# A change to a kernel

A Trainium2 kernel in raw Bass for eight cores. Each change is traced through the code before it is run; then its result is given, and at the end why.

## The inputs

The reference program's inputs, by name, type and shape, before any split over the cores:

~~~text
L0_attn_x: float32 [4, 4096, 1024]
L0_attn_qW: float32 [4, 256, 256]
L0_attn_qb: float32 [4, 256]
L0_attn_kW: float32 [4, 256, 256]
L0_attn_kb: float32 [4, 256]
L0_attn_vW: float32 [4, 256, 256]
L0_attn_vb: float32 [4, 256]
L0_attn_oW: float32 [4, 256, 256]
L0_attn_ob: float32 [4, 256]
L0_attn_J: float32 [1024]
L0_ffn_weight: float32 [1024, 1024]
L0_ffn_bias: float32 [1024]
L1_attn_Wq: float32 [1024, 1024]
L1_attn_bq: float32 [1024]
L1_attn_Wk: float32 [1024, 128]
L1_attn_bk: float32 [128]
L1_attn_Wv: float32 [1024, 128]
L1_attn_bv: float32 [128]
L1_attn_Wo: float32 [1024, 1024]
L1_attn_bo: float32 [1024]
L1_ffn_W_r: float32 [1024, 1024]
L1_ffn_W_k: float32 [1024, 1024]
L1_ffn_W_v: float32 [1024, 1024]
L1_ffn_mu_r: float32 [1024]
L1_ffn_mu_k: float32 [1024]
~~~

## The kernel

This version passes the check below. Parts that the changes do not touch are left out, as marked.

~~~python
import numpy as np
import ml_dtypes
import contextlib
import concourse.bass as bass
import concourse.mybir as mybir
from concourse.bass_utils import run_bass_kernel_spmd
F32 = mybir.dt.float32
BF16 = mybir.dt.bfloat16
F32R = mybir.dt.float32r
I32 = mybir.dt.int32
AF = mybir.ActivationFunctionType
ALU = mybir.AluOpType
AX = mybir.AxisListType
MAGIC = float(np.float32(1.5 * 2 ** 23))
D = 1024
SEQ = 4096
SPAN = 2176
NSL = SPAN // 128
QUAT_TAB = {
    (0, 0): (0, 1), (0, 1): (1, -1), (0, 2): (2, -1), (0, 3): (3, -1),
    (1, 0): (1, 1), (1, 1): (0, 1), (1, 2): (3, -1), (1, 3): (2, 1),
    (2, 0): (2, 1), (2, 1): (3, 1), (2, 2): (0, 1), (2, 3): (1, -1),
    (3, 0): (3, 1), (3, 1): (2, -1), (3, 2): (1, 1), (3, 3): (0, 1),
}
BIAS_SGN = np.array([[1, -1, -1, -1], [1, 1, 1, -1], [1, -1, 1, 1], [1, 1, -1, 1]],
                    np.float32)
TILES = [(2048, 128), (0, 512), (512, 512), (1024, 512), (1536, 512)]
NT = len(TILES)
STEPS = [(T, c, s) for T, (a, w) in enumerate(TILES) for c in range(8) for s in range(32 * w // 512)]
NST = len(STEPS)
SPP = [32 * w // 512 for a, w in TILES]
BASE = [sum(8 * SPP[t] for t in range(T)) for T in range(NT + 1)]
RING = 6
def q_tile(i):
    return (i + 1) % NT
def a_units():
    out = []
    for i in range(8):
        out += [("k", i, 0), ("k", i, 1), ("v", i, 0), ("v", i, 1)]
        if i < NT:
            out += [("q", i, 0), ("q", i, 1)]
    return out
def b_plan():
    plan = {e: {} for e in ("pe", "dve", "act", "pool", "sp")}
    def put(e, it, *what):
        plan[e].setdefault(it, []).append(what)
    def chunk(T, j, o, z, b):
        put("pool", o, "xb", T, j)
        for i in range(8):
# ... lines 50 to 69 left out
    B = BASE[1] + 134
# ... lines 71 to 78 left out
    for T in range(2, NT):
        B = BASE[T]
# ... lines 81 to 85 left out
    L = NT - 1
    B = BASE[L]
# ... lines 88 to 91 left out
    E = NST + 8
# ... lines 93 to 97 left out
    def prep(i, at):
        for n, e in enumerate(at):
            put("pe", e, "pre", *i, n)
            put("dve" if n == 1 else "act", e + 0.5, "prev", *i, n)
# ... lines 102 to 124 left out
    prep((1, -1), [E + 40 + 2.1 * n for n in range(10)])
    prep((2, -1), [E + 62.1 + 1.8 * n for n in range(10)])
    for j in range(4):
        e = E + 80 + 5 * j
        put("pe", e, "yt", L, j)
        put("act", e + 0.4, "yte", L, j)
        prep((3, j), [e + 0.5 + 0.45 * n for n in range(10)])
    for e in plan:
        plan[e] = {it: plan[e][it] for it in sorted(plan[e])}
    return plan
PAIR_AT = {"s": 0.0, "mx": 0.4, "ex": 1.38, "tp": 2.22, "pt": 2.93}
HALF_AT = {"pv": (10.29, 10.12), "na": (11.35, 10.59), "o": (13.86, 14.07), "z3": (14.17, 14.65),
           "r": (20.53, 19.33), "sga": (20.92, 21.67), "k": (22.42, 22.64), "relu": (23.77, 23.78),
           "sq": (24.72, 26.66), "v": (25.96, 24.89), "u": (25.64, 24.58)}
CHUNK_AT = {"resl": 4.9, "res": 6.08, "at": 11.44, "ate": 12.72, "st3": 14.91, "r3": 15.7, "n3": 15.16,
            "xt": 15.24, "xte": 16.27, "mix": 21.45, "sg1": 22.91, "sg2": 25.29, "z4": 29.48, "st4": 32.47,
            "r4": 34.6, "n4": 38.02, "st": 33.83}
ENGINE = {"pe": ("s", "tp", "pv", "at", "o", "xt", "r", "k", "v"),
          "dve": ("mx", "na", "z3", "st3", "n3", "u", "st4", "n4"),
          "act": ("ex", "ate", "r3", "xte", "sga", "sg1", "sg2", "relu", "r4"),
          "pool": ("resl", "res", "mix", "sq", "z4"), "sp": ("st",)}
def c_plan():
    plan = {}
    for e, names in ENGINE.items():
        seq = []
        for t in range(NSL):
            for name in names:
                if name in PAIR_AT:
                    seq += [(8 * t + p + PAIR_AT[name], name, t, p) for p in range(8)]
                elif name in HALF_AT:
                    seq += [(8 * t + HALF_AT[name][nh], name, t, nh) for nh in (0, 1)]
                else:
                    seq.append((8 * t + CHUNK_AT[name], name, t))
            seq += [(8 * t + p + PAIR_AT["pt"], "pt", t, p) for p in range(8) if e == ("act" if p % 2 else "dve")]
        plan[e] = [w[1:] for w in sorted(seq)]
    return plan
class Counts:
    def __init__(self, nc, stack, known):
        self.nc, self.stack, self.known = nc, stack, known
        self.handles, self.n, self.value = {}, {}, {}
    def handle(self, sem):
        if sem not in self.handles:
            self.handles[sem] = self.stack.enter_context(self.nc.semaphore("S_" + sem))
            self.n[sem] = 0
        return self.handles[sem]
    def up(self, sem, *key, by=1):
        h = self.handle(sem)
        self.n[sem] += by
        self.value[(sem,) + key] = self.n[sem]
        return h, by
    def at(self, sem, *key):
        if self.known and (sem,) + key not in self.known:
            raise KeyError((sem,) + key)
        return self.handle(sem), self.known.get((sem,) + key, 1)
def build_program(known):
    nc = bass.Bass("TRN2", target_bir_lowering=False)
    def din(name, shape, dt=F32):
        return nc.dram_tensor(name, shape, dt, kind="ExternalInput").ap()
    XF = din("XF", [D, SEQ])
    XST = din("XST", [SPAN, D])
    QW = din("QW", [4, 256, 256]); QB4 = din("QB4", [128, 8])
    KW = din("KW", [4, 256, 256]); KB4 = din("KB4", [128, 8])
    VW = din("VW", [4, 256, 256]); VBI = din("VBI", [1, D])
    OW = din("OW", [4, 256, 256]); OBI = din("OBI", [1, D])
    JV = din("JV", [128, 8])
    FW = din("FW", [D, D]); FB = din("FB", [1, D])
# ... lines 191 to 194 left out
    WRT = din("WRT", [D, D]); WKT = din("WKT", [D, D]); WVT = din("WVT", [D, D])
    MUR = din("MUR", [128, 8]); MUK = din("MUK", [128, 8])
    BANDM = din("BANDM", [128, 384], BF16)
    IDENT = din("IDENT", [128, 128])
    QD = nc.dram_tensor("QD", [8, 128, SPAN], BF16, kind="Internal").ap()
    WOD = nc.dram_tensor("WOD", [128, 8 * D], BF16, kind="Internal").ap()
    FWD = nc.dram_tensor("FWD", [128, 8 * D], BF16, kind="Internal").ap()
    OBD = nc.dram_tensor("OBD", [1, D], F32, kind="Internal").ap()
    Y2SP = nc.dram_tensor("Y2SP", [SPAN, D], BF16, kind="Internal").ap()
    YOUT = nc.dram_tensor("YOUT", [SPAN, D], F32, kind="ExternalOutput").ap()
    stack = contextlib.ExitStack()
    with (
        nc.sbuf_tensor("TY2", [128, 18496], F32) as TY2t,
        nc.sbuf_tensor("TY3", [128, 18944], F32) as TY3t,
        nc.sbuf_tensor("TE", [128, 20480], BF16) as TEt,
        nc.sbuf_tensor("TX", [128, 5120], F32) as TXt,
        nc.sbuf_tensor("BIASB", [128, 64], F32) as BIASB_t,
        nc.sbuf_tensor("SMALL", [128, 192], F32) as SMALL_t,
        nc.sbuf_tensor("IDB", [128, 128], BF16) as IDB_t,
        nc.psum_tensor("PALL", [128, 4096], F32) as PALL_t,
        stack,
        nc.Block() as block,
    ):
        C = Counts(nc, stack, known)
        up, at = C.up, C.at
        TY2 = TY2t.ap(); TY3 = TY3t.ap(); TE = TEt.ap(); TX = TXt.ap()
        BIASB = BIASB_t.ap(); SMALL = SMALL_t.ap(); PALL = PALL_t.ap(); IDB = IDB_t.ap()
        def bview(t, byte_off, cols):
            return t.bitcast(BF16)[:, byte_off // 2:byte_off // 2 + cols]
        def fview(t, byte_off, cols):
            return t.bitcast(F32)[:, byte_off // 4:byte_off // 4 + cols]
        def PB(b, a, n, dt=None):
            if dt is not None:
                return PALL.bitcast(dt)[:, 1024 * b + a: 1024 * b + a + n]
            return PALL[:, 512 * b + a: 512 * b + a + n]
        def KB(c, a, n, p0=0, np_=128):
            return TY3.bitcast(BF16)[p0:p0 + np_, c * SEQ + a:c * SEQ + a + n]
        def VB(sub, a, n):
            return TY2.bitcast(BF16)[:, sub * D + a:sub * D + a + n]
        ONEB = bview(TY2, 65536, 64)
        ECOL = BIASB[:, 62:63]
        def KTB(sgn, w, ih, half):
            a = (0 if sgn > 0 else 2048) + (w * 2 + ih) * 256 + half * 128
            return bview(TE, 24576, 4096)[:, a:a + 128]
        def QTB(sgn, w, ih, half):
            a = (0 if sgn > 0 else 2048) + (w * 2 + ih) * 256 + half * 128
            return bview(TE, 32768, 4096)[:, a:a + 128]
        VWB = bview(TE, 0, 8 * D)
        VPOS = bview(TY2, 61440, 2048)
        OPOS = bview(TY2, 57344, 2048)
        def OSTG(comp):
            return bview(TY2, 40960 + comp * 4096, 2048)
        VBST = fview(TY2, 36864, 1024)
        OBST = fview(TY2, 32768, 1024)
        OBROW = fview(TY2, 28672, 1024)
        def XA(p, c, a, n):
            if p == 0:
                return bview(TE, 16384, 4096)[:, c * 512 + a:c * 512 + a + n]
            return bview(TY3, 65536, 4096)[:, c * 512 + a:c * 512 + a + n]
        def SQ(h, j, n):
            return TX[:, h * 2048 + j * 512:h * 2048 + j * 512 + n]
        VBB = TX[:, 4096:5120]
        ONEF = TX[:, 0:128]
        def QS(h, j, n):
            return bview(TY2, 65792 + h * 4096, 2048)[:, j * 512:j * 512 + n]
        WB = bview(TE, 0, 8 * D)
        def EXPS(m):
            return bview(TE, 16384, RING * 1024)[:, (m % RING) * 1024:(m % RING + 1) * 1024]
        OBB = fview(TE, 28672, 1024)
        def QB(c, a, n, p0=0, np_=128):
            return TE[p0:p0 + np_, 16384 + c * 512 + a:16384 + c * 512 + a + n]
        def Z(j):
            return TX[:, (j % 4) * 1024:(j % 4 + 1) * 1024]
        FBB = TX[:, 4096:5120]
        def ATT(T, c):
            k = (8 * T + c - 8) % 10 * 512 if T else 4096 + 128 * c
            return bview(TY3, 65536, 5120)[:, k:k + TILES[T][1]]
        TQ = fview(TY2, 65792, 512)
        MQ = fview(TY2, 67840, 512)
        XD = bview(TY2, 69888, 1024)
        XDT = bview(TY2, 71936, 1024)
        def Y2O(T, j):
            return XD if T < NT - 1 else bview(TY2, 51200 + 2048 * j, 1024)
        def TEV(T):
            return "teva" if T == NT - 1 else "tev"
        FWB = bview(TY2, 34816, 8 * D)
        def WFF(T):
            return WB if T < NT - 1 else FWB
        W1QB = bview(TY3, 0, 8 * D)
        W1KB = bview(TY3, 16384, D)
        W1VB = bview(TY3, 18432, D)
        XLAST = bview(TY3, 20480, D)
        B1VB = fview(TY3, 22528, 128)
        def X2(i, ic, a, n):
            t = bview(TY3, 24576 + 8192 * i, 4096) if i < 4 else XLAST
            w = 512 if i < 4 else 128
            return t[:, ic * w + a:ic * w + a + n]
        def K1(a, n, p0=0, np_=128):
            return TY3.bitcast(BF16)[p0:p0 + np_, 28672 + a:28672 + a + n]
        def V1(kc, n=1):
            return bview(TE, 32768 + kc * 256, n * 128)
        def Q1(c, a, n, p0=0, np_=128):
            return TY2.bitcast(BF16)[p0:p0 + np_, c * SPAN + a:c * SPAN + a + n]
        W1OB = bview(TE, 0, 8 * D)
        WRB = bview(TY2, 34816, 8 * D)
        WKB = bview(TE, 16384, 8 * D)
        WVB = bview(TY3, 0, 8 * D)
        def PT(t, p):
            return bview(TY2, 51200 + ((8 * t + p) % 9) * 1536, 768)
        def PX(t, p):
            return bview(TY3, 24576 + (p % 4) * 1536, 768)
        def Z3(t):
            return fview(TY3, 30720 + (t % 2) * 4096, D)
        def X3(t):
            return bview(TY3, 38912 + (t % 4) * 2048, D)
        def Z4(t):
            return fview(TY3, 47104 + (t % 2) * 4096, D)
        ATM1 = bview(TY3, 55296, D)
        B1BB, EX, RL, DF, MF = (fview(TX, 4096 * k, D) for k in range(5))
        XK, SG, KA, AT1 = (bview(TY2, 65792 + 2048 * k, D) for k in range(4))
        def X3T(t):
            return bview(TY3, 65536 + (t % 2) * 2064, 1032).rearrange("p (c x) -> p c x", x=129)
        XR = bview(TY3, 69664, D)
        BAND = bview(TY3, 71712, 384)
        def EDGES(hh):
            return bview(TY3, 71712 + 128 * hh, 512).rearrange("p (x c) -> p x c", c=256)[64 * hh:64 * hh + 64, :, 0:64]
        MU = fview(TY3, 72480, 16)
        def DEN(t, a, n):
            return SMALL[:, (t % 2) * 16 + a:(t % 2) * 16 + a + n]
        def NEGM(t, a, n):
            return SMALL[:, 32 + (t % 2) * 16 + a:32 + (t % 2) * 16 + a + n]
        UNITS = a_units()
        NU = len(UNITS)
        UIDX = {u: i for i, u in enumerate(UNITS)}
        BP = b_plan()
        PREP = [(i, -1, oc) for i in (4, 0, 1, 2) for oc in range(10)]
        for j in range(4):
            PREP += [(NT - 1, j, "yt")] + [(3, j, oc) for oc in range(10)]
        pbank = {w: n % 4 for n, w in enumerate(PREP)}
        def part_of(i, j):
            return (0, TILES[q_tile(i)][1]) if j < 0 else (128 * j, 128)
        def readout(w):
            return ("yte",) + w[:2] if w[2] == "yt" else ("prevv" if w[2] == 1 else "prev",) + w
        CP = c_plan()
        tbank = {w: n % 2 for n, w in enumerate(w for w in CP["pe"] if w[0] in ("tp", "at", "xt"))}
        LASTB = (NT - 1, TILES[-1][1] // 128 - 1)
        def prev_chunk(T, j):
            if T == "w":
                return ("w", j - 1) if j else None
            if j:
                return (T, j - 1)
            return (T - 1, TILES[T - 1][1] // 128 - 1) if T else ("w", 7)
        @block.sync
        def _(y):
            y.dma_start(out=SMALL[:, 0:8], in_=JV).then_inc(*up("jload", by=16))
            y.dma_start(out=SMALL[:, 8:16], in_=KB4).then_inc(*up("kb4", by=16))
            y.dma_start(out=VBST, in_=VBI.broadcast_to([128, D])).then_inc(*up("vbst", by=16))
            y.dma_start(out=SMALL[:, 16:24], in_=QB4).then_inc(*up("qb4", by=16))
            y.dma_start(out=OBST, in_=OBI.broadcast_to([128, D])).then_inc(*up("obst", by=16))
            for comp in range(4):
                y.wait_ge(*at("ostg", comp))
# ... lines 356 to 365 left out
            def q_load(T, c):
                a, w = TILES[T]
                y.dma_start(out=QB(c, 0, w), in_=QD[c, :, a:a + w]).then_inc(*up("ql%d" % c, T, by=16))
# ... lines 369 to 379 left out
            def beside(it):
                for name, *k in BP["sp"].get(it, ()):
                    if name == "fw":
                        if k[0] >= 4:
                            y.wait_ge(*at("quant", "w", k[0] - 4))
                        y.dma_start(out=Z(k[0]), in_=FW[128 * k[0]:128 * k[0] + 128, :]
                                    ).then_inc(*up("zl%d" % (k[0] % 4), "w", k[0], by=16))
                    elif name == "fwst":
                        y.wait_ge(*at("tev", "w", 7))
                        y.dma_start(out=FWD, in_=WB).then_inc(*up("fwst", by=16))
                    elif name == "wld":
                        T, which = k
                        y.wait_ge(*at("fwst"))
                        if which == "o":
                            y.wait_ge(*at("wost"))
                            if T:
                                y.wait_ge(*at("fmm", T - 1, TILES[T - 1][1] // 128 - 1, 1))
                            y.dma_start(out=WB, in_=WOD).then_inc(*up("wld", T, which, by=16))
                        else:
                            y.wait_ge(*(at("omm", T, TILES[T][1] // 128 - 1, 1) if T < NT - 1 else at("pv", NST - 1)))
                            y.dma_start(out=WFF(T), in_=FWD).then_inc(*up("wld", T, which, by=16))
                    elif name == "xld":
                        T, j = k
                        if T > 1 or T == 1 and j == 0:
                            y.wait_ge(*at("y2sp", T - 1, j))
                        else:
                            y.wait_ge(*at("quant", "w", 4 + j))
                        r0 = TILES[T][0] + 128 * j
                        y.dma_start(out=Z(j), in_=XST[r0:r0 + 128, :]).then_inc(*up("zl%d" % j, T, j, by=16))
                    elif name == "y2":
                        T, j = k
                        r0 = TILES[T][0] + 128 * j
                        y.wait_ge(*at("n2", T, j))
                        y.dma_start(out=Y2SP[r0:r0 + 128, :], in_=Y2O(T, j)).then_inc(*up("y2sp", T, j, by=16))
                    elif name == "x2":
                        i, = k
                        a, w = TILES[q_tile(i)]
                        y.wait_ge(*at("y2sp", q_tile(i), w // 128 - 1))
                        y.wait_ge(*at("sc", BASE[4] + (4 + i if i < 4 else 3) * SPP[4] - 1))
                        y.dma_start_transpose((bview(TY3, 24576 + 8192 * i, 4096) if i < 4 else XLAST
                                               ).rearrange("p (c n) -> p c n", n=w), Y2SP[a:a + w, :]
                                              ).then_inc(*up("x2_%d" % i, by=16))
# ... lines 422 to 441 left out
        def _(g):
            def table(dst, W_ap, sem):
                g.dma_start(out=dst.rearrange("p (w h c) -> p w h c", h=2, c=256),
                            in_=W_ap.rearrange("w (h p) c -> p w h c", p=128)).then_inc(*up(sem, by=16))
            def x_load(i):
                src = XF[:, 512 * i:512 * i + 512].rearrange("(c p) n -> p c n", p=128)
                dst = (bview(TE, 16384, 4096) if i % 2 == 0 else bview(TY3, 65536, 4096)
                       ).rearrange("p (c n) -> p c n", n=512)
                if i >= 2:
                    kind = ("q" if i - 2 < NT else "v", i - 2, 1)
                    g.wait_ge(*at("amm", UIDX[kind], 3))
                for c in range(0, 8, 4):
                    g.dma_start(out=dst[:, c:c + 4, :], in_=src[:, c:c + 4, :]).then_inc(*up("x%d" % (i % 2), i, by=16))
# ... lines 455 to 475 left out
            def weight(dst, W_ap, sem):
                g.dma_start(out=dst.rearrange("p (c n) -> p c n", c=8), in_=W_ap.rearrange("(c p) n -> p c n", p=128)
                            ).then_inc(*up(sem, by=16))
            def beside(it):
                for name, *k in BP["pool"].get(it, ()):
                    if name == "xb":
                        T, j = k
                        g.wait_ge(*at("obb"))
                        g.wait_ge(*at("zl%d" % j, T, j))
                        g.tensor_tensor(Z(j), Z(j), OBB, ALU.add).then_inc(*up("xb", T, j))
                    elif name == "xf":
                        T, j = k
                        g.wait_ge(*at("fbb"))
                        g.wait_ge(*at("quant", T, j))
                        g.tensor_tensor(Z(j), Z(j), FBB, ALU.add).then_inc(*up("xf", T, j))
                    elif name == "w1qkv":
                        g.wait_ge(*at("sc", BASE[4] + 2 * SPP[4] - 1))
                        weight(W1QB, W1Q, "w1q")
                        g.wait_ge(*at("sc", BASE[4] + 3 * SPP[4] - 1))
                        weight(W1KB, W1K, "w1k")
                        weight(W1VB, W1V, "w1v")
                        g.dma_start(out=B1VB, in_=B1V.broadcast_to([128, 128])).then_inc(*up("b1v", by=16))
                    elif name == "w1o":
                        g.wait_ge(*at("omm", NT - 1, 3, 1))
                        weight(W1OB, W1O, "w1o")
                    elif name == "wk":
                        g.wait_ge(*at("pv", NST - 1))
                        g.wait_ge(*at("xb", NT - 1, 3))
                        weight(WKB, WKT, "wk")
                    else:
                        g.wait_ge(*at("fmm", NT - 1, 3, 1))
                        weight(WRB, WRT, "wr")
            for it in BP["pool"]:
                beside(it)
            g.wait_ge(*at("y2sp", *LASTB))
            g.wait_ge(*at("pre", *PREP[-1]))
            weight(WVB, WVT, "wv")
            g.memset(X3T(1)[:, :, 128:129], 0.0).then_inc(*up("x3zero"))
            for name, t, *k in CP["pool"]:
                if name == "resl":
                    if t >= 2:
                        g.wait_ge(*at("n3", t - 2))
                    else:
                        g.wait_ge(*at("pre", *PREP[-1]))
                    g.dma_start(out=Z3(t), in_=Y2SP[128 * t:128 * t + 128, :]).then_inc(*up("resl%d" % (t % 2), t, by=16))
                elif name == "res":
                    g.wait_ge(*at("b1o"))
                    g.wait_ge(*at("resl%d" % (t % 2), t))
                    g.tensor_tensor(Z3(t), Z3(t), B1BB, ALU.add).then_inc(*up("res", t))
                elif name == "mix":
                    new, old = X3T(t)[:, :, 1:129], X3T(t)[:, :, 0:128]
                    d3, m3 = (f.rearrange("p (c x) -> p c x", x=128) for f in (DF, MF))
                    g.wait_ge(*at("xte", t))
                    g.wait_ge(*at("xte", t - 1) if t else at("x3zero"))
                    g.tensor_copy(X3T(t)[:, :, 0:1], X3T(t - 1)[:, :, 128:129]).then_inc(*up("edge", t))
                    g.wait_ge(*at("edge", t))
                    if t:
                        g.wait_ge(*at("mix", t - 1, 1))
                    g.tensor_tensor(d3, new, old, ALU.subtract).then_inc(*up("dif", t))
                    g.wait_ge(*at("dif", t))
                    g.wait_ge(*at("mu"))
                    for i, (dst, name_) in enumerate(((XR, "rmm"), (XK, "kmm"))):
                        if i:
                            g.wait_ge(*at("mix", t, 0))
                        if t:
                            g.wait_ge(*at(name_, t - 1, 0))
                            g.wait_ge(*at(name_, t - 1, 1))
                        g.tensor_tensor(m3, d3, MU[:, 8 * i:8 * i + 8].unsqueeze(2).broadcast_to([128, 8, 128]), ALU.mult
                                        ).then_inc(*up("mixm", t, i))
                        g.wait_ge(*at("mixm", t, i))
                        g.tensor_tensor(dst.rearrange("p (c x) -> p c x", x=128), m3, old, ALU.add
                                        ).then_inc(*up("mix", t, i))
                elif name == "sq":
                    nh, = k
                    g.wait_ge(*at("relu", t, nh))
                    if t:
                        g.wait_ge(*at("vmm", t - 1, 0))
                        g.wait_ge(*at("vmm", t - 1, 1))
                    rl = RL[:, 512 * nh:512 * nh + 512]
                    g.tensor_tensor(KA[:, 512 * nh:512 * nh + 512], rl, rl, ALU.mult).then_inc(*up("sq2", t, nh))
                else:
                    g.wait_ge(*at("u", t, 0))
                    g.wait_ge(*at("u", t, 1))
                    g.tensor_tensor(Z4(t), Z4(t), X3(t), ALU.add).then_inc(*up("z4", t))
        @block.scalar
        def _(s):
# ... lines 562 to 582 left out
            def rstd_b(name, T, j):
                base = 96 + 16 * j if name == "r1" else 160
                var = SMALL[:, base + 13:base + 14]
                s.wait_ge(*at(name + "v", T, j))
                s.activation(var, var, AF.Ln, bias=1e-5).then_inc(*up(name + "ln", T, j))
                s.wait_ge(*at(name + "ln", T, j))
                s.activation(var, var, AF.Exp, scale=-0.5).then_inc(*up(name, T, j))
            def beside(it):
                for name, T, j, *k in BP["act"].get(it, ()):
                    if name in ("r1", "r2"):
                        rstd_b(name, T, j)
                        continue
                    if name == "tev":
                        s.wait_ge(*at("tmm", T, j))
                        s.wait_ge(*at("fmm", *prev_chunk(T, j), 1))
                        s.activation(XDT, PB(4, 0, 1024, BF16), AF.Copy).then_inc(*up("teva", T, j))
                        continue
                    if name == "yte":
                        s.wait_ge(*at("yt", T, j))
                        s.activation(bview(TY3, 24576 + 8192 * 3, 4096).rearrange("p (c n) -> p c n", n=512)
                                     [:, :, 128 * j:128 * j + 128],
                                     PB(pbank[(T, j, "yt")], 0, 1024, BF16).rearrange("p (c n) -> p c n", n=128),
                                     AF.Copy).then_inc(*up("yte", T, j))
                        continue
                    oc, = k
                    x, w = part_of(T, j)
                    a = TILES[q_tile(T)][0] + x
                    s.wait_ge(*at("pre", T, j, oc))
                    s.wait_ge(*at("b1"))
                    if oc == 0:
                        dst, col = K1(128 + a, w), 40
                    else:
                        dst, col = Q1(oc - 2, a, w), 30 + oc
                        if (T, j, oc) == PREP[2]:
                            s.wait_ge(*at("pvf", NT - 1, 7))
                    s.activation(dst, PB(pbank[(T, j, oc)], 0, w), AF.Identity, bias=BIASB[:, col:col + 1]
                                 ).then_inc(*up("prev", T, j, oc))
            s.wait_ge(*at("cv"))
            s.activation(ECOL, BIASB[:, 63:64], AF.Exp).then_inc(*up("ec"))
            for m in range(NST):
                beside(m)
# ... lines 624 to 627 left out
                             ).then_inc(*up("exp", m))
            for it in BP["act"]:
                if it >= NST:
                    beside(it)
            s.wait_ge(*at("y2sp", *LASTB))
            for name, t, *k in CP["act"]:
                if name == "ex":
                    p, = k
                    s.wait_ge(*at("mx", t, p))
                    for hh in (0, 1):
                        c = 2 * p + hh
                        if hh == 0 and 8 * t + p >= 4:
                            s.wait_ge(*at("tp", t if p > 3 else t - 1, (p - 4) % 8))
                        op = s.activation(PX(t, p)[:, hh * 384:hh * 384 + 384], PB(2 * (p % 2) + hh, 0, 384), AF.Exp,
                                          bias=NEGM(t, c, 1), scale=1.0, accum_out=DEN(t, 8 * hh + p, 1))
                    op.then_inc(*up("ex", t, p))
                elif name == "pt":
                    p, = k
# ... lines 646 to 656 left out
                elif name == "xte":
                    s.wait_ge(*at("xtm", t))
                    if t >= 2:
                        s.wait_ge(*at("mix", t - 2, 1))
                        s.wait_ge(*at("edge", t - 1))
                    s.activation(X3T(t)[:, :, 1:129], PB(4 + tbank[("xt", t)], 0, D, BF16).rearrange(
                        "p (c x) -> p c x", x=128), AF.Copy).then_inc(*up("xte", t))
                elif name == "sga":
                    nh, = k
# ... lines 666 to 694 left out
        def _(v):
            def chain(op):
                op.then_inc(*up("dv", C.n.get("dv", 0)))
                v.wait_ge(C.handle("dv"), C.n["dv"])
# ... lines 699 to 736 left out
            def big_weight(dst, pos, comp):
                for ob in range(4):
                    w_idx, sgn = QUAT_TAB[(ob, comp)]
                    op = v.tensor_scalar(dst.rearrange("p (h c) -> p h c", c=D)[:, :, ob * 256:(ob + 1) * 256],
                                         pos[:, w_idx * 512:(w_idx + 1) * 512].rearrange("p (h c) -> p h c", c=256),
                                         float(sgn), None, ALU.mult)
                return op
# ... lines 744 to 827 left out
            def beside(it):
                for name, T, j, *k in BP["dve"].get(it, ()):
                    if name == "quant":
                        quant(T, j)
                    elif name == "tev":
                        v.wait_ge(*at("tmm", T, j))
                        src = PB(4, 0, 1024, BF16)
                        if T == "w":
                            v.tensor_copy(WB.rearrange("p (c o) -> p c o", o=D)[:, :, j * 128:j * 128 + 128],
                                          src.rearrange("p (c o) -> p c o", o=128)).then_inc(*up("tev", T, j))
                        else:
                            p = prev_chunk(T, j)
                            if p[0] != "w":
                                v.wait_ge(*at("fmm", *p, 1))
                            v.tensor_copy(XDT, src).then_inc(*up("tev", T, j))
                    elif name == "z1":
                        add_stats("z1", j, T, "omm", 96 + 16 * j, ("xb", T, j))
                    elif name == "n1":
                        v.wait_ge(*at("r1", T, j))
                        v.tensor_scalar(Z(j), Z(j), SMALL[:, 108 + 16 * j:109 + 16 * j],
                                        SMALL[:, 109 + 16 * j:110 + 16 * j], ALU.subtract, ALU.mult
                                        ).then_inc(*up("n1", T, j))
                    elif name == "z2":
                        add_stats("z2", j, T, "fmm", 160, ("xf", T, j))
                    elif name == "prev":
                        x, w = part_of(T, j)
                        if (T, j, 1) == PREP[1]:
                            v.wait_ge(*at("sc", NST - 1))
                            v.memset(K1(0, 128), 0.0)
                            v.memset(K1(128 + SPAN, 128), 0.0)
                            v.memset(V1(0), 0.0)
                            v.memset(V1(1 + NSL), 0.0).then_inc(*up("pads"))
                            v.wait_ge(*at("b1v"))
                        v.wait_ge(*at("pre", T, j, 1))
                        v.tensor_tensor(V1(1 + 4 * T + x // 128, w // 128).rearrange("p (c d) -> p c d", d=128),
                                        PB(pbank[(T, j, 1)], 0, w).rearrange("p (c d) -> p c d", d=128),
                                        B1VB.unsqueeze(1).broadcast_to([128, w // 128, 128]), ALU.add
                                        ).then_inc(*up("prevv", T, j, 1))
                    elif name == "n2":
                        v.wait_ge(*at("r2", T, j))
                        if T < NT - 1 and j + 1 < TILES[T][1] // 128:
                            v.wait_ge(*at("tmm", T, j + 1))
                        elif T < NT - 1 and j:
                            v.wait_ge(*at("y2sp", T, j - 1))
                        v.tensor_scalar(Y2O(T, j), Z(j), SMALL[:, 172:173], SMALL[:, 173:174], ALU.subtract, ALU.mult
                                        ).then_inc(*up("n2", T, j))
            def att_out(T, c):
                w = TILES[T][1]
                NM, DN = MQ[:, 0:w], TQ[:, 0:w]
# ... lines 877 to 901 left out
                elif old >= 8:
                    v.wait_ge(*at("omm", old // 8, TILES[old // 8][1] // 128 - 1, 1))
                v.tensor_tensor(ATT(T, c)[:, 0:w], NM, DN, ALU.mult).then_inc(*up("att", T, c))
                v.wait_ge(*at("att", T, c))
            for n in range(NST + 8):
# ... lines 907 to 911 left out
            for it in BP["dve"]:
                if it >= NST + 8:
                    beside(it)
            v.wait_ge(*at("y2sp", *LASTB))
            NA_FIRST = 0 if HALF_AT["na"][0] < HALF_AT["na"][1] else 1
            for name, t, *k in CP["dve"]:
                if name == "mx":
                    p, = k
                    s_ = PALL[:, 1024 * (p % 2):1024 * (p % 2) + 1024].rearrange("p (b x) -> p b x", x=512)[:, :, 0:384]
                    v.wait_ge(*at("s1", t, p))
                    if t >= 2 and p == 0:
                        v.wait_ge(*at("ex", t - 2, 7))
                    v.tensor_reduce(NEGM(t, 2 * p, 2), s_, AX.X, ALU.max, negate=True).then_inc(*up("mx", t, p))
                elif name == "pt":
                    p, = k
# ... lines 927 to 931 left out
                elif name == "na":
                    nh, = k
                    if nh == NA_FIRST:
                        v.wait_ge(*at("ex", t, 7))
                        chain(v.reciprocal(SMALL[:, 176:192], DEN(t, 0, 16)))
                        if t:
# ... lines 938 to 944 left out
                elif name == "z3":
                    nh, = k
                    zh = Z3(t)[:, nh * 512:nh * 512 + 512]
                    v.wait_ge(*at("res", t))
                    v.wait_ge(*at("omm1", t, nh))
                    v.tensor_tensor(zh, PB(6 + nh, 0, 512), zh, ALU.add).then_inc(*up("z3", t, nh))
                elif name in ("st3", "st4"):
                    z, base = (Z3(t), 128) if name == "st3" else (Z4(t), 144)
                    if name == "st3":
                        v.wait_ge(*at("z3", t, 0))
                        v.wait_ge(*at("z3", t, 1))
                        if t:
                            v.wait_ge(*at("n3", t - 1))
                    else:
                        v.wait_ge(*at("z4", t))
                        if t:
                            v.wait_ge(*at("n4", t - 1))
                    for nh in range(2):
                        op = v.bn_stats(SMALL[:, base + 6 * nh:base + 6 * nh + 6], z[:, nh * 512:nh * 512 + 512])
                    chain(op)
                    v.bn_aggr(SMALL[:, base + 12:base + 14], SMALL[:, base:base + 12]
                              ).then_inc(*up("r3v" if name == "st3" else "r4v", t))
                elif name == "n3":
                    v.wait_ge(*at("r3", t))
                    if t >= 4:
                        v.wait_ge(*at("z4", t - 4))
                    v.tensor_scalar(X3(t), Z3(t), SMALL[:, 140:141], SMALL[:, 141:142], ALU.subtract, ALU.mult
                                    ).then_inc(*up("n3", t))
                elif name == "u":
                    nh, = k
                    v.wait_ge(*at("vmm", t, nh))
                    v.wait_ge(*at("sg2", t))
                    if t >= 2:
                        v.wait_ge(*at("yout%d" % (t % 2), t - 2))
                    v.tensor_tensor(Z4(t)[:, nh * 512:nh * 512 + 512], PB(6 + nh, 0, 512), SG[:, nh * 512:nh * 512 + 512],
                                    ALU.mult).then_inc(*up("u", t, nh))
                else:
                    v.wait_ge(*at("r4", t))
# ... lines 983 to 985 left out
        def _(t):
# ... lines 987 to 1028 left out
            def sums_by_head(m, first, last):
                for d in (0, 1):
                    for hh in (0, 1):
                        op = t.matmul(PB(7, 0, 512)[64 * hh:64 * hh + 64, :], ONEB,
                                      EXPS(m + d)[:, hh * 512:hh * 512 + 512], start=(first and d == 0),
                                      stop=(last and d == 1), tile_position=(0, 64 * hh))
                return op
# ... lines 1036 to 1066 left out
            def free(b):
                if bank[b]:
                    t.wait_ge(*at(*bank[b]))
# ... lines 1070 to 1079 left out
            def beside(it):
                for name, T, j, *part in BP["pe"].get(it, ()):
                    if name == "o":
                        if part[0] == 0:
                            t.wait_ge(*at("wld", T, "o"))
                            t.wait_ge(*at("att", T, 7))
                        product("omm", T, j, part[0], lambda ic: ATT(T, ic)[:, 128 * j:128 * j + 128],
                                WB, "z1")
                    elif name == "t":
                        t.wait_ge(*at("quant", T, j))
                        t.wait_ge(*at("idb"))
                        free(4)
                        for c in range(8):
                            op = t.transpose(PB(4, c * 128, 128, BF16), XD[:, c * 128:c * 128 + 128], IDB)
                        op.then_inc(*up("tmm", T, j))
                        bank[4] = (TEV(T), T, j)
                    elif name == "yt":
                        n = PREP.index((T, j, "yt"))
                        t.wait_ge(*at("n2", T, j))
                        t.wait_ge(*at(*readout(PREP[n - 4])))
                        for c in range(8):
                            op = t.transpose(PB(pbank[PREP[n]], c * 128, 128, BF16), Y2O(T, j)[:, c * 128:c * 128 + 128],
                                             IDB)
                        op.then_inc(*up("yt", T, j))
                    elif name == "pre":
                        oc, = part
                        n = PREP.index((T, j, oc))
                        if oc == 0:
                            t.wait_ge(*(at("x2_%d" % T) if j < 0 else at("yte", NT - 1, j)))
                        if n < 3:
                            t.wait_ge(*at(("w1k", "w1v", "w1q")[oc]))
                        if n >= 4:
                            t.wait_ge(*at(*readout(PREP[n - 4])))
                        elif n == 0:
                            t.wait_ge(*at("exp", NST - 1))
                        a, w = part_of(T, j)
                        dst = PB(pbank[PREP[n]], 0, w)
                        for x in range(0, w, 128 if oc == 1 else w):
                            for ic in range(8):
                                if oc == 1:
                                    op = t.matmul(dst[:, x:x + 128], X2(T, ic, a + x, 128),
                                                  W1VB[:, 128 * ic:128 * ic + 128], start=(ic == 0), stop=(ic == 7))
                                else:
                                    lhsT = (W1KB[:, 128 * ic:128 * ic + 128] if oc == 0 else
                                            W1QB[:, D * ic + 128 * (oc - 2):D * ic + 128 * (oc - 1)])
                                    op = t.matmul(dst, lhsT, X2(T, ic, a, w), start=(ic == 0), stop=(ic == 7))
                        op.then_inc(*up("pre", T, j, oc))
                    else:
                        if part[0] == 0:
                            t.wait_ge(*at("wld", T, "f"))
                            t.wait_ge(*at(TEV(T), T, j))
                        product("fmm", T, j, part[0], lambda ic: XDT[:, 128 * ic:128 * ic + 128], WFF(T), "z2")
# ... lines 1132 to 1140 left out
            for it in BP["pe"]:
                if it >= NST + 8:
                    beside(it)
            t.wait_ge(*at("y2sp", *LASTB))
            t.wait_ge(*at("band"))
            t.wait_ge(*at("pads"))
            t.wait_ge(*at("prev", 3, 3, 9))
            t.wait_ge(*at("prevv", 3, 3, 1))
            bank[6] = ("pvf", NT - 1, 7)
            bank[7] = ("pvf", NT - 1, 7)
            def square(name, t_, nh, lhs, weight, done):
                free(6 + nh)
                for ic in range(8):
                    op = t.matmul(PB(6 + nh, 0, 512), lhs[:, 128 * ic:128 * ic + 128],
                                  weight[:, ic * D + nh * 512:ic * D + nh * 512 + 512], start=(ic == 0), stop=(ic == 7))
                op.then_inc(*up(name, t_, nh))
                bank[6 + nh] = done
            for name, t_, *k in CP["pe"]:
                if name == "s":
                    p, = k
                    if 8 * t_ + p >= 2:
                        t.wait_ge(*at("ex", t_ if p > 1 else t_ - 1, (p - 2) % 8))
                    whole = t_ == 0 and p < 2
                    if whole:
                        for hh in (0, 1):
                            t.matmul(PB(2 * p + hh, 0, 384), IDB, BAND, start=True, stop=False, skip_group_check=True)
                    for hf in (0, 1):
# ... lines 1168 to 1181 left out
                elif name == "tp":
                    p, = k
                    b_ = 4 + tbank[("tp", t_, p)]
                    t.wait_ge(*at("ex", t_, p))
                    free(b_)
                    for x in range(6):
# ... lines 1188 to 1220 left out
                elif name == "r":
                    nh, = k
                    t.wait_ge(*at("mix", t_, 0))
                    t.wait_ge(*at("wr"))
                    square("rmm", t_, nh, XR, WRB, ("sga", t_, nh))
                elif name == "k":
                    nh, = k
                    t.wait_ge(*at("mix", t_, 1))
                    t.wait_ge(*at("wk"))
                    free(6 + nh)
                    for oc in range(4 * nh, 4 * nh + 4):
                        for ic in range(8):
                            op = t.matmul(PB(6 + nh, (oc % 4) * 128, 128), WKB[:, ic * D + oc * 128:ic * D + oc * 128 + 128],
                                          XK[:, 128 * ic:128 * ic + 128], start=(ic == 0), stop=(ic == 7))
                    op.then_inc(*up("kmm", t_, nh))
                    bank[6 + nh] = ("relu", t_, nh)
                else:
                    nh, = k
                    t.wait_ge(*at("sq2", t_, 0))
                    t.wait_ge(*at("sq2", t_, 1))
                    t.wait_ge(*at("wv"))
                    square("vmm", t_, nh, KA, WVB, ("u", t_, nh))
        values = C.value
    return nc, values
def build():
    return build_program(build_program({})[1])[0]
# ... lines 1247 to 1290 left out
def out_slice(core):
    return (0, 0, SEQ - SPAN + 129) if core % 2 == 0 else (129, SEQ - SPAN + 129, SPAN - 129)
def kernel(**inputs):
    nc = build()
    in_maps = [make_inputs(c, inputs) for c in range(8)]
    res = run_bass_kernel_spmd(nc, in_maps, core_ids=list(range(8)))
    out = np.empty((4, SEQ, D), np.float32)
    for c in range(8):
        l0, g0, n = out_slice(c)
        out[c // 2, g0:g0 + n] = res.results[c]["YOUT"][l0:l0 + n]
    return out
~~~

## The check

Each version is built for the chip and then run in the instruction-level simulator with its race detector on. The run must end, and the outputs must be finite and agree with the reference within bounds. A version can fail by a data race, a semaphore race, a deadlock, NaN or inf, wrong values, a read of memory that it has not written, or a refusal by the build. The simulator fills memory that was never written with NaN and refuses most reads of bytes that still belong to an earlier tile.

## Change 1, to the kernel above

~~~diff
--- before.py
+++ after.py
@@ -40,6 +40,9 @@
         if i < NT:
             out += [("q", i, 0), ("q", i, 1)]
     return out
+KEPT = 0
+LATE = [(j, part) for j in range(KEPT, 4) for part in range(3)]
+LATE_OC = ((0, 2, 3, 4), (5, 6, 7, 8), (9, 1))
 def b_plan():
     plan = {e: {} for e in ("pe", "dve", "act", "pool", "sp")}
     def put(e, it, *what):
@@ -128,7 +131,8 @@
         e = E + 80 + 5 * j
         put("pe", e, "yt", L, j)
         put("act", e + 0.4, "yte", L, j)
-        prep((3, j), [e + 0.5 + 0.45 * n for n in range(10)])
+        if j < KEPT:
+            prep((3, j), [e + 0.5 + 0.45 * n for n in range(10)])
     for e in plan:
         plan[e] = {it: plan[e][it] for it in sorted(plan[e])}
     return plan
@@ -139,6 +143,8 @@
 CHUNK_AT = {"resl": 4.9, "res": 6.08, "at": 11.44, "ate": 12.72, "st3": 14.91, "r3": 15.7, "n3": 15.16,
             "xt": 15.24, "xte": 16.27, "mix": 21.45, "sg1": 22.91, "sg2": 25.29, "z4": 29.48, "st4": 32.47,
             "r4": 34.6, "n4": 38.02, "st": 33.83}
+LATE_AT = (1.5, 0.8)
+END_AT = {'mixk': (20.6,), 'sq': (24.1, 24.2), 'u': (26.6, 26.7), 'z4': (27,)}
 ENGINE = {"pe": ("s", "tp", "pv", "at", "o", "xt", "r", "k", "v"),
           "dve": ("mx", "na", "z3", "st3", "n3", "u", "st4", "n4"),
           "act": ("ex", "ate", "r3", "xte", "sga", "sg1", "sg2", "relu", "r4"),
@@ -148,14 +154,28 @@
     for e, names in ENGINE.items():
         seq = []
         for t in range(NSL):
+            if t == NSL - 1 and e == "dve":
+                names += ("mixk", "sq", "z4")
+            elif t == NSL - 1 and e == "pool":
+                names = ("resl", "res", "mix")
             for name in names:
-                if name in PAIR_AT:
+                if e == "dve" and t == NSL - 1 and name in END_AT:
+                    seq += [(8 * t + x, name, t, *((n,) if name in HALF_AT else ())) for n, x in enumerate(END_AT[name])]
+                elif name in PAIR_AT:
                     seq += [(8 * t + p + PAIR_AT[name], name, t, p) for p in range(8)]
                 elif name in HALF_AT:
                     seq += [(8 * t + HALF_AT[name][nh], name, t, nh) for nh in (0, 1)]
                 else:
                     seq.append((8 * t + CHUNK_AT[name], name, t))
             seq += [(8 * t + p + PAIR_AT["pt"], "pt", t, p) for p in range(8) if e == ("act" if p % 2 else "dve")]
+        for n, (j, part) in enumerate(LATE):
+            at_ = LATE_AT[0] + LATE_AT[1] * n
+            if e == "pe":
+                seq.append((at_, "p3", j, part))
+            elif e == "act":
+                seq.append((at_ + 0.7, "p3e", j, part))
+            elif e == "dve" and part == 2:
+                seq.append((at_ + 1, "p3v", j))
         plan[e] = [w[1:] for w in sorted(seq)]
     return plan
 class Counts:
@@ -309,7 +329,8 @@
             return bview(TY3, 38912 + (t % 4) * 2048, D)
         def Z4(t):
             return fview(TY3, 47104 + (t % 2) * 4096, D)
-        ATM1 = bview(TY3, 55296, D)
+        ATM1 = bview(TY3, 20480, D)
+        MFK = fview(TY3, 16384, D)
         B1BB, EX, RL, DF, MF = (fview(TX, 4096 * k, D) for k in range(5))
         XK, SG, KA, AT1 = (bview(TY2, 65792 + 2048 * k, D) for k in range(4))
         def X3T(t):
@@ -329,7 +350,8 @@
         BP = b_plan()
         PREP = [(i, -1, oc) for i in (4, 0, 1, 2) for oc in range(10)]
         for j in range(4):
-            PREP += [(NT - 1, j, "yt")] + [(3, j, oc) for oc in range(10)]
+            PREP += [(NT - 1, j, "yt")] + [(3, j, oc) for oc in range(10) if j < KEPT]
+        FIRST = (3, KEPT - 1) if KEPT else (2, -1)
         pbank = {w: n % 4 for n, w in enumerate(PREP)}
         def part_of(i, j):
             return (0, TILES[q_tile(i)][1]) if j < 0 else (128 * j, 128)
@@ -508,15 +530,16 @@
             for it in BP["pool"]:
                 beside(it)
             g.wait_ge(*at("y2sp", *LASTB))
-            g.wait_ge(*at("pre", *PREP[-1]))
-            weight(WVB, WVT, "wv")
             g.memset(X3T(1)[:, :, 128:129], 0.0).then_inc(*up("x3zero"))
             for name, t, *k in CP["pool"]:
                 if name == "resl":
                     if t >= 2:
                         g.wait_ge(*at("n3", t - 2))
                     else:
-                        g.wait_ge(*at("pre", *PREP[-1]))
+                        g.wait_ge(*at("pre", 2, -1, 9))
+                        if t == 1:
+                            g.wait_ge(*at("p3", *LATE[-1]))
+                            weight(WVB, WVT, "wv")
                     g.dma_start(out=Z3(t), in_=Y2SP[128 * t:128 * t + 128, :]).then_inc(*up("resl%d" % (t % 2), t, by=16))
                 elif name == "res":
                     g.wait_ge(*at("b1o"))
@@ -534,7 +557,7 @@
                     g.tensor_tensor(d3, new, old, ALU.subtract).then_inc(*up("dif", t))
                     g.wait_ge(*at("dif", t))
                     g.wait_ge(*at("mu"))
-                    for i, (dst, name_) in enumerate(((XR, "rmm"), (XK, "kmm"))):
+                    for i, (dst, name_) in enumerate(((XR, "rmm"), (XK, "kmm"))[:1 if t == NSL - 1 else 2]):
                         if i:
                             g.wait_ge(*at("mix", t, 0))
                         if t:
@@ -631,7 +654,17 @@
                     beside(it)
             s.wait_ge(*at("y2sp", *LASTB))
             for name, t, *k in CP["act"]:
-                if name == "ex":
+                if name == "p3e":
+                    part, = k
+                    s.wait_ge(*at("p3", t, part))
+                    b_, a = 6 + LATE.index((t, part)) % 2, 1536 + 128 * t
+                    for n, oc in enumerate(LATE_OC[part]):
+                        if oc != 1:
+                            op = s.activation(K1(128 + a, 128) if oc == 0 else Q1(oc - 2, a, 128), PB(b_, 128 * n, 128),
+                                              AF.Identity, bias=BIASB[:, 40:41] if oc == 0 else
+                                              BIASB[:, 30 + oc:31 + oc])
+                    op.then_inc(*up("p3e", t, part))
+                elif name == "ex":
                     p, = k
                     s.wait_ge(*at("mx", t, p))
                     for hh in (0, 1):
@@ -915,7 +948,11 @@
             v.wait_ge(*at("y2sp", *LASTB))
             NA_FIRST = 0 if HALF_AT["na"][0] < HALF_AT["na"][1] else 1
             for name, t, *k in CP["dve"]:
-                if name == "mx":
+                if name == "p3v":
+                    v.wait_ge(*at("p3e", t, 2))
+                    v.tensor_tensor(V1(13 + t), PB(6 + LATE.index((t, 2)) % 2, 128, 128), B1VB, ALU.add
+                                    ).then_inc(*up("p3v", t))
+                elif name == "mx":
                     p, = k
                     s_ = PALL[:, 1024 * (p % 2):1024 * (p % 2) + 1024].rearrange("p (b x) -> p b x", x=512)[:, :, 0:384]
                     v.wait_ge(*at("s1", t, p))
@@ -956,7 +993,7 @@
                         if t:
                             v.wait_ge(*at("n3", t - 1))
                     else:
-                        v.wait_ge(*at("z4", t))
+                        v.wait_ge(*(at("z4", t) if t < NSL - 1 else at("z4v")))
                         if t:
                             v.wait_ge(*at("n4", t - 1))
                     for nh in range(2):
@@ -970,6 +1007,26 @@
                         v.wait_ge(*at("z4", t - 4))
                     v.tensor_scalar(X3(t), Z3(t), SMALL[:, 140:141], SMALL[:, 141:142], ALU.subtract, ALU.mult
                                     ).then_inc(*up("n3", t))
+                elif name == "mixk":
+                    old = X3T(t)[:, :, 0:128]
+                    d3, m3 = (f.rearrange("p (c x) -> p c x", x=128) for f in (DF, MFK))
+                    v.wait_ge(*at("dif", t))
+                    v.wait_ge(*at("mu"))
+                    v.wait_ge(*at("kmm", t - 1, 0))
+                    v.wait_ge(*at("kmm", t - 1, 1))
+                    chain(v.tensor_tensor(m3, d3, MU[:, 8:16].unsqueeze(2).broadcast_to([128, 8, 128]), ALU.mult))
+                    v.tensor_tensor(XK.rearrange("p (c x) -> p c x", x=128), m3, old, ALU.add).then_inc(*up("mixk"))
+                elif name == "sq":
+                    nh, = k
+                    v.wait_ge(*at("relu", t, nh))
+                    v.wait_ge(*at("vmm", t - 1, 0))
+                    v.wait_ge(*at("vmm", t - 1, 1))
+                    rl = RL[:, 512 * nh:512 * nh + 512]
+                    v.tensor_tensor(KA[:, 512 * nh:512 * nh + 512], rl, rl, ALU.mult).then_inc(*up("sqv", nh))
+                elif name == "z4":
+                    v.wait_ge(*at("u", t, 0))
+                    v.wait_ge(*at("u", t, 1))
+                    v.tensor_tensor(Z4(t), Z4(t), X3(t), ALU.add).then_inc(*up("z4v"))
                 elif name == "u":
                     nh, = k
                     v.wait_ge(*at("vmm", t, nh))
@@ -1144,8 +1201,9 @@
             t.wait_ge(*at("y2sp", *LASTB))
             t.wait_ge(*at("band"))
             t.wait_ge(*at("pads"))
-            t.wait_ge(*at("prev", 3, 3, 9))
-            t.wait_ge(*at("prevv", 3, 3, 1))
+            t.wait_ge(*at("prev", *FIRST, 9))
+            t.wait_ge(*at("prevv", *FIRST, 1))
+            t.wait_ge(*at("yte", NT - 1, 3))
             bank[6] = ("pvf", NT - 1, 7)
             bank[7] = ("pvf", NT - 1, 7)
             def square(name, t_, nh, lhs, weight, done):
@@ -1156,8 +1214,27 @@
                 op.then_inc(*up(name, t_, nh))
                 bank[6 + nh] = done
             for name, t_, *k in CP["pe"]:
-                if name == "s":
+                if name == "p3":
+                    part, = k
+                    b_ = 6 + LATE.index((t_, part)) % 2
+                    free(b_)
+                    for n, oc in enumerate(LATE_OC[part]):
+                        for ic in range(8):
+                            x = X2(3, ic, 128 * t_, 128)
+                            if oc == 1:
+                                op = t.matmul(PB(b_, 128 * n, 128), x, W1VB[:, 128 * ic:128 * ic + 128],
+                                              start=(ic == 0), stop=(ic == 7))
+                            else:
+                                lhsT = (W1KB[:, 128 * ic:128 * ic + 128] if oc == 0 else
+                                        W1QB[:, D * ic + 128 * (oc - 2):D * ic + 128 * (oc - 1)])
+                                op = t.matmul(PB(b_, 128 * n, 128), lhsT, x, start=(ic == 0), stop=(ic == 7))
+                    op.then_inc(*up("p3", t_, part))
+                    bank[b_] = ("p3v", t_) if part == 2 else ("p3e", t_, part)
+                elif name == "s":
                     p, = k
+                    if p == 0 and t_ - 11 in range(KEPT, 4):
+                        t.wait_ge(*at("p3e", t_ - 11, 2))
+                        t.wait_ge(*at("p3v", t_ - 11))
                     if 8 * t_ + p >= 2:
                         t.wait_ge(*at("ex", t_ if p > 1 else t_ - 1, (p - 2) % 8))
                     whole = t_ == 0 and p < 2
@@ -1225,7 +1302,7 @@
                     square("rmm", t_, nh, XR, WRB, ("sga", t_, nh))
                 elif name == "k":
                     nh, = k
-                    t.wait_ge(*at("mix", t_, 1))
+                    t.wait_ge(*(at("mix", t_, 1) if t_ < NSL - 1 else at("mixk")))
                     t.wait_ge(*at("wk"))
                     free(6 + nh)
                     for oc in range(4 * nh, 4 * nh + 4):
@@ -1236,8 +1313,8 @@
                     bank[6 + nh] = ("relu", t_, nh)
                 else:
                     nh, = k
-                    t.wait_ge(*at("sq2", t_, 0))
-                    t.wait_ge(*at("sq2", t_, 1))
+                    for hf in (0, 1):
+                        t.wait_ge(*(at("sq2", t_, hf) if t_ < NSL - 1 else at("sqv", hf)))
                     t.wait_ge(*at("wv"))
                     square("vmm", t_, nh, KA, WVB, ("u", t_, nh))
         values = C.value
~~~

### Trace

1. Hunks in order.
- Constants: `KEPT = 0`, so `LATE` holds 12 (j, part) entries. `LATE_OC` splits the ten oc values 4/4/2.
- `b_plan`: `prep((3, j), ...)` is dropped for all j; `yt`/`yte` stay.
- `c_plan`: adds p3 (PE), p3e (ACT), p3v (DVE). At t=16, mixk, sq and z4 go to DVE and pool keeps resl, res, mix.
- Views: `ATM1` moves to TY3 byte 20480; new `MFK` at 16384.
- `PREP` loses its (3,j,oc) entries; `FIRST = (2, -1)`.
- Pool: two `pre` waits change, the WVB load moves into resl t=1, and mix is cut at t=16.
- ACT: p3e. DVE: p3v, mixk, sq, z4, and the st4 wait.
- PE: start waits, p3, waits before s at t 11..14, and k and v waits at t=16. Banks 6 and 7.

2. TY3 bytes while p3 is alive. p3 reads W1QB 0..16384, W1KB to 18432, W1VB to 20480 and X2(3) 49152..57344; p3v reads B1VB 22528..23040. Candidate overwriters:
- WVB 0..16384: pool runs `g.wait_ge(*at("p3", *LATE[-1]))` first. The skill's TensorE page says matmuls complete in program order, so all twelve p3 are done.
- ATM1 20480..22528: this is XLAST, last read by pre(4,-1,·). Its old place, 55296, lay inside X2(3).
- Z4(0) 47104..51200 and Z4(1) 51200..55296 do overlap X2(3). Their first write is u(0), which waits `at("vmm", t, nh)`; PE issues that at 24.89, after p3's last at 10.3. Closed.
- MFK 16384..20480: written at t=16 after kmm(15).
- PX 24576..30720, Z3 30720..38912 and X3 38912..47104 lie in X2(0..2). `pre(2,-1,9)` gates resl directly; PX and X3 follow PE work issued after those reads.
- K1 starts at 57344, where X2(3) ends.

3. Is X2(3) written before p3? yte copies to `bview(TY3, 24576 + 8192 * 3, 4096)`, and PE now waits `at("yte", NT - 1, 3)`, ACT's last of four. The W1 weights were waited on by PE at n < 3.

4. The shortened PREP. Entries 0..39 are unchanged; yt are 40..43, on banks 0..3. Entry 40 waits prev(2,-1,6), 43 waits prev(2,-1,9): all exist. s(0,0) then writes banks 0..3, and the yte wait frees them. `at("pre", *PREP[-1])` would now name an absent key, but both printed uses are removed. Omitted lines cannot be judged.

5. p3 indices. For j=0: K1(128+1536), Q1(oc−2,1536) and V1(13), against the old `V1(1 + 4 * T + x // 128)` = 1+12+0. For j=3: a=1920, V1(16). Bias columns 40 and 30+oc match `prev`. b1 and b1v were waited on earlier by ACT and DVE.

6. p3 banks. Part 2 indices 2, 5, 8, 11 fall on banks 6, 7, 6, 7, and `LATE.index((t, 2)) % 2` in p3v agrees. In a bank each oc has its own 128 columns, with groups run one after another; a later `start` clears bits, not finished data. In part 2 ACT reads oc 9, then DVE waits `at("p3e", t, 2)` and reads columns 128..255; bank then names p3v. ACT and DVE never overlap there, and PE returns only after `free`.

7. Does the new interleave deadlock at the start? PE: s(0,0), s(0,1), p3#0 (1.5, bank 6), s(0,2), tp(0,0), p3#1 (2.3, bank 7), s(0,3), p3#2 (3.1, waits p3e#0, at 2.2 on ACT). p3#4 at 4.7 waits p3v(0) on DVE at 4.1; ahead of that are mx(0,3) at 3.4 and pt(0,0), fed by PE work before 3.3. Closed.

8. The end of p3 meets pv(0,1) at 10.12, pv(0,0) at 10.29 and p3#11 at 10.3. pv's banks are in omitted lines; if they are 6 and 7, p3#11 waits na(0,1), DVE 10.59. DVE ahead of it has mx(1,2) at 10.4, needing s(1,2) (PE 10.0) and ex(1,0) (ACT 9.38), all before p3e#11 at ACT 11.0. p3v(3) at 11.3 follows na(0,1). No cycle appears. Pool's resl(1) at 12.9 waits p3#11, and pool owes nothing to it beforehand.

9. Do readers see the late K, Q and V? Chunk 12+j is first a right neighbour at t=11+j. `t.wait_ge(*at("p3e", t_ - 11, 2))` and p3v precede s(t_,0). For t=11, j=0 covers chunk 12; t=14 covers 15. Lower parts are earlier on ACT's strict FIFO. pv comes later on PE.

10. t=16 mixk (DVE 148.6). `dif(16)` is pool's, following edge(16) and xte(16), so d3 and `old` are complete. XK is free by both kmm(15) waits. `chain` orders MFK's write and read. Pool concurrently writes MF and XR, reading DF: separate bytes. Pool reaches mix(16) (149.45) after sq(15), before z4(15); xte(16) needs n3(16), DVE 143.16, already issued. No cycle.

11. sq (152.1) waits relu(16) and both vmm(15). RL, KA, DF, MFK and XK are SBUF, legal for DVE. v(16) waits `sqv`. v issues nh=1 first, yet u(16,0) waits its own recorded count. u also waits yout(14), fed by n4(14) at 150.02, ahead of 154.6.

12. z4 on DVE reads X3(16), which DVE itself wrote in n3(16), and the skill's VectorE page warns that same-engine read-after-write is not safe unaided. Is there a wait? u's vmm(16) follows kmm, mixk, dif, xte and the transposes of X3(16), whose wait is in omitted lines but necessarily on n3 since PE reads X3. z4 waits u(16,0) and u(16,1); st4 waits z4v. st4(15) at 152.47 waits pool z4(15), fed by u(15), earlier on DVE. Closed.

13. Removed names at t = 16 that another engine waited for: mix(16,1), sq2(16), z4(16). Printed readers use mix(t−1 or t−2), z4(t−4), and the diverted st4, k and v. No printed line asks for an absent key.

14. `X3T(1)` memset now runs without a pre wait. Its bytes, 67600 on, lie in ATT; y2sp LASTB implies the last omm read them.

15. Forecast: no fault follows from the printed lines. The riskiest new access is p3's read of X2(3) and W1QB beside the running final loop. It is closed by the yte wait before, `at("p3", *LATE[-1])` before WVB, and u's vmm wait before Z4. Remaining doubt rests on omitted lines. A pass is expected.

Verdict before the run: it passes the check (chance of passing: 86 in 100).

### Result

The version passed the check.

## Why change 1 passed

A near version deadlocked:

~~~text
DeadlockException: Deadlock detected!
simulate(): machine quiescent with 5 timeline(s) still parked — deadlock:
  Core 0: PE waits for DVE, DVE waits for PE.
  Core 0: PE is stuck at I-32497 (EventSemaphore, just after kernel.py:1307): S_sqv (Sem250) is 0 and must be >= 1. DVE I-10131 (TensorTensor, kernel.py:1022) would add 1, but comes 7 instructions after I-10124, where DVE is stuck; 1 more instruction would add to it.
  Core 0: DVE is stuck at I-10124 (EventSemaphore, just before kernel.py:1033): S_vmm (Sem184) is 32 and must be >= 33. PE I-32508 (Matmult, kernel.py:1209) would add 1, but comes 11 instructions after I-32497, where PE is stuck; 1 more instruction would add to it.
[cut]
~~~

From that version to this one:

~~~diff
--- before.py
+++ after.py
@@ -142,7 +142,8 @@
            "sq": (24.72, 26.66), "v": (25.96, 24.89), "u": (25.64, 24.58)}
 CHUNK_AT = {"resl": 4.9, "res": 6.08, "at": 11.44, "ate": 12.72, "st3": 14.91, "r3": 15.7, "n3": 15.16,
-            "xt": 15.24, "xte": 16.27, "mix": 21.45, "mixk": 20.6, "sg1": 22.91, "sg2": 25.29, "z4": 29.48, "st4": 32.47,
+            "xt": 15.24, "xte": 16.27, "mix": 21.45, "sg1": 22.91, "sg2": 25.29, "z4": 29.48, "st4": 32.47,
             "r4": 34.6, "n4": 38.02, "st": 33.83}
 LATE_AT = (1.5, 0.8)
+END_AT = {'mixk': (20.6,), 'sq': (24.1, 24.2), 'u': (26.6, 26.7), 'z4': (27,)}
 ENGINE = {"pe": ("s", "tp", "pv", "at", "o", "xt", "r", "k", "v"),
           "dve": ("mx", "na", "z3", "st3", "n3", "u", "st4", "n4"),
@@ -159,5 +160,7 @@
                 names = ("resl", "res", "mix")
             for name in names:
-                if name in PAIR_AT:
+                if e == "dve" and t == NSL - 1 and name in END_AT:
+                    seq += [(8 * t + x, name, t, *((n,) if name in HALF_AT else ())) for n, x in enumerate(END_AT[name])]
+                elif name in PAIR_AT:
                     seq += [(8 * t + p + PAIR_AT[name], name, t, p) for p in range(8)]
                 elif name in HALF_AT:
~~~

The place most likely to break is the order on the DVE's queue in the last chunk, t = 16, where the squares moved from Pool to the DVE. The DVE now runs both `sq` and `u`. The chain is circular unless the squares come first: `u` waits `at("vmm", t, nh)`, and PE issues those matmuls only after waiting `at("sqv", hf)` for both halves.

`END_AT` keeps it right. Its `'sq': (24.1, 24.2), 'u': (26.6, 26.7), 'z4': (27,)` put the squares at 152.1 and 152.2, `u` at 154.6 and 154.7, and `z4` at 155, and the new branch in `c_plan` applies these for the DVE at `NSL - 1`.

The near version lacked that branch, so `HALF_AT` sorted `u` for nh = 1 at 128 + 24.58 = 152.58, ahead of the first `sq` at 152.72. Its message shows this: DVE waits for `S_vmm` to go from 32 (two per chunk for sixteen chunks) to 33, the first `vmm` of t = 16. PE waits for `S_sqv` to reach 1, and the DVE instruction that would add it, I-10131, comes 7 instructions after the stuck I-10124.

The rule, that a queue stuck on a wait never reaches the later increment that would free it, comes from the code and the message.

The trace in hindsight. The forecast was right. Step 11 decided it: it holds the numbers 152.1 for `sq` and 154.6 for `u`, and that PE's v waits `sqv`. It never asks whether `u` could stand ahead of `sq`, so the order that mattered is recorded but not argued, and step 1 does not name `END_AT`. Step 15 names the read of X2(3) as riskiest, while the near run shows the DVE order was.

One step has a slip: step 4 says that s(0,0) writes banks 0..3, but the printed `PB(2 * p + hh, 0, 384)` gives s(0,0) banks 0 and 1 and s(0,1) banks 2 and 3. The `yte` wait stands ahead of both, so the conclusion holds. Step 12 infers the wait on n3 from left-out lines, and step 8 supposes pv's banks. The pass does not show those lines, but it shows that no race or deadlock came of either in the simulated run, and that no lookup of step 13 failed. It says nothing about the chip, where neither version was run.

To carry over. When work moves onto an engine whose queue already holds an instruction that waits, through another engine, for that work's result, compare the sorted positions of both: the moved producer must come before that consumer.
